# Transposed post-attention activations for the shared experts: a DRAM round trip in place of repeated PE transposes, with the last projection block's schedule rebalanced

A Trainium2 kernel in raw Bass, reviewed for correctness before it was run.

## The reference

~~~python
import numpy as np
import jax
import jax.numpy as jnp
def _softmax(x, axis=-1):
    return jax.nn.softmax(x, axis=axis)
def _gelu(x):
    return jax.nn.gelu(x, approximate=True)
def _silu(x):
    return jax.nn.silu(x)
def _sigmoid(x):
    return jax.nn.sigmoid(x)
def _layernorm(x, axis=-1, eps=1e-05):
    m = jnp.mean(x, axis=axis, keepdims=True)
    v = jnp.var(x, axis=axis, keepdims=True)
    return (x - m) / jnp.sqrt(v + eps)
def _scatter_add(tgt, idx, src, axis=0):
    return tgt.at[idx].add(src)
def _segment_sum(src, seg, n):
    return jax.ops.segment_sum(src, seg, n)
kernel_name = 'mk_seq_postln_d1_jaxref_r4_426656'
def setup_inputs(seed: int=0):
    np.random.seed(seed)
    _w = jnp.asarray
    def _L0_attn_setup():
        import jax, jax.numpy as jnp
        import numpy as np
        from jax import lax
        H = 16
        MB = 16
        LR = 1.0
        ROPE_BASE = 10000.0
        LN_EPS = 1e-05
        def _rotate_half(u):
            u1, u2 = jnp.split(u, 2, axis=-1)
            return jnp.concatenate([-u2, u1], axis=-1)
        key = jax.random.key(seed)
        ks = jax.random.split(key, 4)
        B, S, D = (4, 1024, 512)
        x = jax.random.normal(ks[0], (B, S, D), dtype=jnp.float32)
        scale = 1.0 / np.sqrt(D)
        Wk = jax.random.normal(ks[1], (D, D), dtype=jnp.float32) * scale
        Wv = jax.random.normal(ks[2], (D, D), dtype=jnp.float32) * scale
        Wo = jax.random.normal(ks[3], (D, D), dtype=jnp.float32) * scale
        ln_gamma = jnp.ones((D,), dtype=jnp.float32)
        ln_beta = jnp.zeros((D,), dtype=jnp.float32)
        return {'x': x, 'Wk': Wk, 'Wv': Wv, 'Wo': Wo, 'ln_gamma': ln_gamma, 'ln_beta': ln_beta}
    _L0_attn_in = _L0_attn_setup()
    def _L0_ffn_setup():
        import jax, jax.numpy as jnp
        import numpy as np
        H = 512
        E = 8
        TOPK = 2
        I_MOE = 256
        I_SH = 1024
        def _silu_and_mul(gu):
            g, u = jnp.split(gu, 2, axis=-1)
            return jax.nn.silu(g) * u
        key = jax.random.key(seed)
        ks = jax.random.split(key, 6)
        s = lambda *sh: 1.0 / np.sqrt(sh[-2])
        hidden_states = jax.random.normal(ks[0], (2, 256, H), dtype=jnp.float32)
        w_gate = jax.random.normal(ks[1], (H, E), dtype=jnp.float32) * (1.0 / np.sqrt(H))
        w_gate_up = jax.random.normal(ks[2], (E, H, 2 * I_MOE), dtype=jnp.float32) * (1.0 / np.sqrt(H))
        w_down = jax.random.normal(ks[3], (E, I_MOE, H), dtype=jnp.float32) * (1.0 / np.sqrt(I_MOE))
        w_sh_gate_up = jax.random.normal(ks[4], (H, 2 * I_SH), dtype=jnp.float32) * (1.0 / np.sqrt(H))
        w_sh_down = jax.random.normal(ks[5], (I_SH, H), dtype=jnp.float32) * (1.0 / np.sqrt(I_SH))
        return {'hidden_states': hidden_states, 'w_gate': w_gate, 'w_gate_up': w_gate_up, 'w_down': w_down, 'w_sh_gate_up': w_sh_gate_up, 'w_sh_down': w_sh_down}
    _L0_ffn_in = _L0_ffn_setup()
    _d = {'L0_attn_x': _L0_attn_in['x'], 'L0_attn_Wk': _L0_attn_in['Wk'], 'L0_attn_Wv': _L0_attn_in['Wv'], 'L0_attn_Wo': _L0_attn_in['Wo'], 'L0_attn_ln_gamma': _L0_attn_in['ln_gamma'], 'L0_attn_ln_beta': _L0_attn_in['ln_beta'], 'L0_ffn_w_gate': _L0_ffn_in['w_gate'], 'L0_ffn_w_gate_up': _L0_ffn_in['w_gate_up'], 'L0_ffn_w_down': _L0_ffn_in['w_down'], 'L0_ffn_w_sh_gate_up': _L0_ffn_in['w_sh_gate_up'], 'L0_ffn_w_sh_down': _L0_ffn_in['w_sh_down']}
    _x0 = _d['L0_attn_x']
    _d['L0_attn_x'] = jax.random.normal(jax.random.fold_in(jax.random.key(seed), 1), (4, 512, 512), dtype=_x0.dtype)
    del _x0
    return _d
def reference(L0_attn_x, L0_attn_Wk, L0_attn_Wv, L0_attn_Wo, L0_attn_ln_gamma, L0_attn_ln_beta, L0_ffn_w_gate, L0_ffn_w_gate_up, L0_ffn_w_down, L0_ffn_w_sh_gate_up, L0_ffn_w_sh_down):
    def _L0_attn_ref(x, Wk, Wv, Wo, ln_gamma, ln_beta):
        import jax, jax.numpy as jnp
        import numpy as np
        from jax import lax
        H = 16
        MB = 16
        LR = 1.0
        ROPE_BASE = 10000.0
        LN_EPS = 1e-05
        def _rotate_half(u):
            u1, u2 = jnp.split(u, 2, axis=-1)
            return jnp.concatenate([-u2, u1], axis=-1)
        B, S, Dm = x.shape
        Dh = Dm // H
        k = (x @ Wk.T).reshape(B, S, H, Dh).transpose(0, 2, 1, 3)
        v = (x @ Wv.T).reshape(B, S, H, Dh).transpose(0, 2, 1, 3)
        inv_freq = 1.0 / ROPE_BASE ** (jnp.arange(0, Dh, 2, dtype=jnp.float32) / Dh)
        t = jnp.arange(S, dtype=jnp.float32)
        freqs = t[:, None] * inv_freq[None, :]
        emb = jnp.concatenate([freqs, freqs], axis=-1)
        cos, sin = (jnp.cos(emb), jnp.sin(emb))
        k = k * cos + _rotate_half(k) * sin
        nmb = S // MB
        k_c = k.reshape(B, H, nmb, MB, Dh).transpose(2, 0, 1, 3, 4)
        v_c = v.reshape(B, H, nmb, MB, Dh).transpose(2, 0, 1, 3, 4)
        W0 = jnp.broadcast_to(jnp.eye(Dh, dtype=x.dtype), (B, H, Dh, Dh))
        inv_n = 2.0 / (MB * Dh)
        def step(W, kv):
            kc, vc = kv
            z = jnp.einsum('bhsd,bhde->bhse', kc, W)
            grad = jnp.einsum('bhsd,bhse->bhde', kc, (z - vc) * inv_n)
            return (W - LR * grad, z)
        _, zs = lax.scan(step, W0, (k_c, v_c))
        out = zs.transpose(1, 2, 0, 3, 4).reshape(B, H, S, Dh)
        out = out.transpose(0, 2, 1, 3).reshape(B, S, Dm)
        mu = jnp.mean(out, axis=-1, keepdims=True)
        var = jnp.var(out, axis=-1, keepdims=True)
        out = (out - mu) * lax.rsqrt(var + LN_EPS) * ln_gamma + ln_beta
        return out @ Wo.T
    def _L0_ffn_ref(hidden_states, w_gate, w_gate_up, w_down, w_sh_gate_up, w_sh_down):
        import jax, jax.numpy as jnp
        import numpy as np
        H = 512
        E = 8
        TOPK = 2
        I_MOE = 256
        I_SH = 1024
        def _silu_and_mul(gu):
            g, u = jnp.split(gu, 2, axis=-1)
            return jax.nn.silu(g) * u
        orig_shape = hidden_states.shape
        x = hidden_states.reshape(-1, orig_shape[-1])
        router_logits = x @ w_gate
        probs = jax.nn.softmax(router_logits, axis=-1)
        topk_w, topk_ids = jax.lax.top_k(probs, TOPK)
        topk_w = topk_w / jnp.sum(topk_w, axis=-1, keepdims=True)
        combine = jnp.sum(topk_w[..., None] * jax.nn.one_hot(topk_ids, E, dtype=x.dtype), axis=1)
        gu = jnp.einsum('th,ehf->etf', x, w_gate_up)
        act = _silu_and_mul(gu)
        eo = jnp.einsum('eti,eih->eth', act, w_down)
        routed = jnp.einsum('te,eth->th', combine, eo)
        shared = _silu_and_mul(x @ w_sh_gate_up) @ w_sh_down
        return (routed + shared).reshape(orig_shape)
    x = L0_attn_x
    x = _layernorm(x + _L0_attn_ref(x, L0_attn_Wk, L0_attn_Wv, L0_attn_Wo, L0_attn_ln_gamma, L0_attn_ln_beta), axis=-1)
    x = _layernorm(x + _L0_ffn_ref(x, L0_ffn_w_gate, L0_ffn_w_gate_up, L0_ffn_w_down, L0_ffn_w_sh_gate_up, L0_ffn_w_sh_down), axis=-1)
    return x
_drawn_inputs = setup_inputs
def setup_inputs(seed=0):
    import zlib
    import numpy as np
    out = dict(_drawn_inputs(seed))
    spreads = {'L0_attn_ln_gamma': (1.0, 0.2), 'L0_attn_ln_beta': (0.0, 0.1)}
    factors = {}
    for name, (base, spread) in spreads.items():
        noise = np.random.default_rng([zlib.crc32(name.encode()), seed]).standard_normal(out[name].shape)
        drawn = base * np.exp(spread * noise) if base else spread * noise
        out[name] = jnp.asarray(drawn.astype(out[name].dtype))
    for name, factor in factors.items():
        out[name] = (out[name] * factor).astype(out[name].dtype)
    return out
~~~

## The kernel before

This version passed the check below.

Parts that the change does not touch are left out, as marked.

~~~python
from contextlib import ExitStack
import numpy as np
import concourse.bass as bass
from concourse import mybir
F32 = mybir.dt.float32
F32R = mybir.dt.float32r
ALU = mybir.AluOpType
ACT = mybir.ActivationFunctionType
AX = mybir.AxisListType.X
NT = 16
NB = 4
EPS = 1e-5
RT = 23
FULL = 16
SLOTS = FULL * 256 + (RT - FULL) * 128
COLS = SLOTS // 128
ORDER = [0, 1, 16, 2, 3, 17, 4, 5, 18, 6, 7, 19, 8, 9, 20, 10, 11, 21, 12, 13, 22, 14, 15]
UNITS = (0, 2, 4, 1, 6, 3, 5, 7)
HALVES = (2, 1, 2, 0, 2, 1, 1, 0, 2, 1, 1, 0, 2, 1, 0, 0)
OPENING = (1, 1, 0, 1, 2, 1, 2, 0, 2, 1, 2, 0, 2, 1, 0, 0)
WARM = 10
SCAN, DRAIN = (2.6, 1.3, 1.9, 0.6), 2.3
CHAIN, DOWN, TURN = 1.3, 1.3, 0.4
class Queue:
    def __init__(self, sem):
        self.sem, self.count, self.items, self.seen = sem, 0, [], {}
    def wait(self, *tokens):
        for t in tokens:
            if t is None:
                continue
            sem, value = t
            if self.seen.get(id(sem), 0) < value:
                self.seen[id(sem)] = value
                self.items.append(("w", sem, value))
    def op(self, fn, *tokens, inc=True):
        self.wait(*tokens)
        self.items.append(("i", fn, self.sem if inc else None, 1))
        if inc:
            self.count += 1
            return (self.sem, self.count)
        return None
    def dma(self, out, in_, stream, *tokens):
        self.wait(*tokens)
        stream.count += 16
        self.items.append(("i", lambda e: e.dma_start(out, in_), stream.sem, 16))
        return (stream.sem, stream.count)
    def play(self, eng):
        for it in self.items:
            if it[0] == "w":
                eng.wait_ge(it[1], it[2])
            else:
                ins = it[1](eng)
                if it[2] is not None:
                    ins.then_inc(it[2], it[3])
class Stream:
    def __init__(self, sem):
        self.sem, self.count = sem, 0
def program(nc, xT, xtok, wkT, wvT, woT, gam, bet, wg, wgu, wd, wsgu, wsd, cosd, sind, maskd, negid, identd, lowd, constd, upd, out):
    ctx = ExitStack()
    with ctx:
        def sem(name):
            return ctx.enter_context(nc.semaphore(name))
        def sb(stack, name, shape, dt=F32):
            return stack.enter_context(nc.sbuf_tensor(name, [128] + shape, dt))
        PE, DV, AC, PO, SP = (Queue(sem(n)) for n in ("s_pe", "s_dve", "s_act", "s_pool", "s_sp"))
        bank = [ctx.enter_context(nc.psum_tensor(f"bank{i}", [128, 512], F32)) for i in range(8)]
# ... lines 67 to 71 left out
        mv = sb(ctx, "mv", [4, 2])
        rstd = sb(ctx, "rstd", [4, 2])
        eid = ctx.enter_context(nc.sbuf_tensor("eid", [128, RT], mybir.dt.int32))
        sb(ctx, "padh", [88])
        x1 = sb(ctx, "x1", [NT, 512])
        RAW = sb(ctx, "RAW", [2, 4096])
        GH = sb(ctx, "GH", [2, 4, 512], F32R)
        GL = sb(ctx, "GL", [2, 4, 512], F32R)
        xh = sb(ctx, "xh", [4, 512], F32R)
        xl = sb(ctx, "xl", [4, 512], F32R)
        d_const = Stream(sem("d_const"))
        x1d = nc.dram_tensor("x1d", (2048, 512), F32, kind="Internal").ap()
        yd = nc.dram_tensor("yd", (SLOTS, 512), F32, kind="Internal").ap()
        d_x1d = [Stream(sem(f"d_x1d{k}")) for k in range(NB)]
        items = [("sh", n) for n in range(4)] + [("ex", j) for j in ORDER] + [("sh", n) for n in range(4)]
        d_raw = [Stream(sem("d_raw0")), Stream(sem("d_raw1"))]
        gloaded, dloaded, gdone_, ddone_, gused, dused = {}, {}, {}, {}, {}, {}
        d_rawd = [Stream(sem("d_rawd0")), Stream(sem("d_rawd1"))]
        eid_tok = [None]
        graw = RAW[:, :, 0:2048].rearrange("p a (k n) -> p a k n", k=4)
        draw = RAW[:, :, 2048:3072].rearrange("p a (k n) -> p a k n", k=2)
        DH = xh[:].rearrange("p (a k) n -> p a k n", a=2)
        DL = xl[:].rearrange("p (a k) n -> p a k n", a=2)
        def chunked(ap):
            return ap.rearrange("(k p) n -> p k n", p=128)
        def rawp(w):
            return w % 2 if w > 1 else 0
        def load_g(w, dst, s):
            n = items[w][1]
            SP.dma(dst[:, :, 0:256], chunked(wsgu[:, n * 256:n * 256 + 256]), s)
            gloaded[w] = SP.dma(dst[:, :, 256:512], chunked(wsgu[:, 1024 + n * 256:1280 + n * 256]), s)
        def load_d(w):
            n, p = items[w][1], rawp(w)
            dloaded[w] = SP.dma(draw[:, p, :, :], chunked(wsd[n * 256:n * 256 + 256, :]), d_rawd[p])
        which = {}
        def load_gate(w):
            kind, n = items[w]
            p = rawp(w)
            SP.wait(*(scan_done[3] if w == 3 else gdone_[{2: 1}.get(w, w - 2)]))
            if kind == "sh":
                load_g(w, graw[:, p, :, :], d_raw[p])
            else:
                SP.wait(eid_tok[0])
                s = d_raw[p]
                s.count += 16
                def gate(e):
                    which[w] = e.value_load(eid[0:1, n:n + 1], min_val=0, max_val=7)
                    return e.dma_start(graw[:, p, :, :], wgu[bass.ds(which[w], 1), :, :].rearrange("a (k p) n -> p (a k) n", p=128))
                SP.items.append(("i", gate, s.sem, 16))
                gloaded[w] = (s.sem, s.count)
        def load_down(w):
            kind, n = items[w]
            p = rawp(w)
            SP.wait(*(scan_done[3] if w == 3 else ddone_[{2: 1}.get(w, w - 2)]))
            if kind == "sh":
                load_d(w)
# ... lines 128 to 136 left out
        def split_g(w, ks=(0, 2)):
# ... lines 138 to 142 left out
            gdone_[w] = out
        def halves_of(w, k):
            return gdone_[w][0:2] if k < 2 else gdone_[w][2:4]
        def split_d(w):
# ... lines 147 to 160 left out
        def low_g0(k, a):
            b = DV.op(lambda e: e.tensor_tensor(GL[:, 0, k:k + 2, :], xr[:, k:k + 2, :], GH[:, 0, k:k + 2, :].bitcast(F32), ALU.subtract),
                      a, gloaded[0], a_last[0])
            gdone_[0] = gdone_.get(0, ()) + (a, b)
        def split(hi, lo, src, *tokens, free=(), rest=DV):
            a = AC.op(lambda e: e.activation(hi, src, ACT.Copy), *tokens, *free)
            b = rest.op(lambda e: e.tensor_tensor(lo, src, hi.bitcast(F32), ALU.subtract), a, *tokens, *free)
# ... lines 168 to 173 left out
        WH, WL = GH, GL
        KK = RAW[:].rearrange("p a (b n) -> p a b n", b=2)
        vst1 = part(pa, "late", "vst1", [8, 256])
        r = part(pa, "late", "r", [2, 2, 512])
        OH = part(pa, "late", "OH", [4, 512], F32R)
        OL = part(pa, "late", "OL", [4, 512], F32R)
# ... lines 180 to 187 left out
        W = [part(pa, "late", "WA", [256]), part(pa, "late", "WB", [256])]
# ... lines 189 to 207 left out
        RH = part(ctx, "first", "RH", [2, 4, 256], F32R)
        RL = part(ctx, "first", "RL", [2, 4, 256], F32R)
# ... lines 210 to 222 left out
        WW = sb(ctx, "WW", [2, NT])
        SI = ctx.enter_context(nc.sbuf_tensor("SI", [128, 2, NT], mybir.dt.uint32))
        SB = ctx.enter_context(nc.sbuf_tensor("SB", [128, 2, 2, NT], mybir.dt.uint32))
        idxu = ctx.enter_context(nc.sbuf_tensor("idxu", [128, COLS + 1], mybir.dt.uint32))
# ... lines 227 to 233 left out
        XH, XL = (XH0, XH1), (XL0, XL1)
# ... lines 235 to 322 left out
        def arrange(q, u, b, t):
# ... lines 324 to 328 left out
            if j == 0:
                kb, shb, tb_, f = rope_bufs[hg % 2 if q == 0 else 0]
                a = AC.op(lambda e: e.activation(kb, bank[b][:], ACT.Copy), t, *f)
                free[b] = (a,)
                def v4(ap):
                    return ap.rearrange("p (n b s) -> p n b s", n=8, b=4)
                def tab(ap):
                    v = ap[:, q * 128:q * 128 + 128].rearrange("p (n s) -> p n s", n=8)
                    return v.unsqueeze(2).to_broadcast([128, 8, 4, 16])
# ... lines 338 to 458 left out
        def t_one(i):
            b = 6
            for g in range(4):
                t = PE.op(lambda e, g=g: e.transpose(bank[b][:, g * 128:g * 128 + 128], zT[:, g * 128:g * 128 + 128], ident[:]),
                          state["zT"], *free[b], inc=(g == 3))
            state["T1"] = t
        def hi_z(i):
            state["oh"] = AC.op(lambda e: e.activation(oh[:].rearrange("p a b -> p (a b)"), zT[:], ACT.Copy), state["zT"], state.get("WO"))
        def stats_one(i):
            state["ol"] = DV.op(lambda e: e.tensor_tensor(ol[:].rearrange("p a b -> p (a b)"), zT[:], oh[:].rearrange("p a b -> p (a b)").bitcast(F32), ALU.subtract),
                                state["oh"], state["zT"], state.get("WO"))
            state["n1"] = norm_stats(bank[6][:], state["T1"], 0)
            free[6] = ((DV.sem, DV.count),)
        def fetch_x(i):
            xtok_in[i] = SP.dma(x1[:, i, :], xtok[i * 128:i * 128 + 128, :], d_xt[i % 2], state.get(("xb", i - 2)), *(t_wos if i >= 12 else ()))
        xtok_in = {}
        def residual(i):
            state["xb", i] = PO.op(lambda e: e.tensor_tensor(x1[:, i, :], x1[:, i, :], bias[:], ALU.add), xtok_in[i], t_bias[0])
        def t_wo_(i):
            b = 7
            n = 0
            for k in range(4):
                for aa, ww in ((oh, OH), (oh, OL), (ol, OH)):
                    n += 1
                    t = PE.op(lambda e, k=k, aa=aa, ww=ww, n=n: e.matmul(bank[b][:], aa[:, k, :], ww[:, k, :], start=(n == 1), stop=(n == 12)),
                              state["oh"], state["ol"], *t_wos, *free[b], inc=(n == 12))
            state["WO"] = t
        def stats_two(i):
            a = DV.op(lambda e: e.scalar_tensor_tensor(out=x1[:, i, :], in0=bank[7][:], scalar=rstd[:, 0, 1:2], in1=x1[:, i, :],
                                                       op0=ALU.mult, op1=ALU.add), state["WO"], state["n1"], state["xb", i])
            free[7] = (a,)
            n2 = norm_stats(x1[:, i, :], a, 1)
            state["n2"] = PO.op(lambda e: e.tensor_scalar(mv[:, 1, 1:2], mv[:, 1, 0:1], rstd[:, 1, 1:2], -1.0, ALU.mult, ALU.mult), n2)
        def norm_two(i):
            state["x1"] = AC.op(lambda e: e.activation(x1[:, i, :], x1[:, i, :], ACT.Identity, bias=mv[:, 1, 1:2], scale=rstd[:, 1, 1:2]),
                                state["n2"])
            mvfree[1] = state["x1"]
            x1done[i] = state["x1"]
            t_x1d[i // 4] = SP.dma(x1d[i * 128:i * 128 + 128, :], x1[:, i, :], d_x1d[i // 4], state["x1"])
        x1done, t_x1d = {}, {}
        def t_three(i):
            b = 7
            for g in range(4):
                t = PE.op(lambda e, g=g: e.transpose(bank[b][:, g * 128:g * 128 + 128], x1[:, i, g * 128:g * 128 + 128], ident[:]),
                          x1done[i], *free[b], inc=(g == 3))
            a = AC.op(lambda e: e.activation(x1f[:].rearrange("p a b -> p (a b)"), bank[b][:], ACT.Copy), t, state.get("R"))
            free[b] = (a,)
            state["x1f"] = a
        def router(i):
            b = 6
            for k in range(4):
                t = PE.op(lambda e, k=k: e.matmul(bank[b][:, 0:8], x1f[:, k, :], wgs[:, k, :], start=(k == 0), stop=(k == 3)),
                          state["x1f"], t_c2, *free[b], inc=(k == 3))
            state["R"] = t
            state["lg"] = AC.op(lambda e: e.activation(logits[:, i, :], bank[b][:, 0:8], ACT.Copy), t)
            free[b] = (state["lg"],)
        early = []
        xfree = [None, None]
        xtok_ = {}
        def turn_x(i, base=4):
            b, h, c = base + i % 2, (i // 4) % 2, (i % 4) * 128
            for g in range(4):
                t = PE.op(lambda e, g=g: e.transpose(bank[b][:, g * 128:g * 128 + 128], x1[:, i, g * 128:g * 128 + 128], ident[:]),
                          x1done[i], *free[b], inc=(g == 3))
            free[b] = split(XH[h][:, :, c:c + 128], XL[h][:, :, c:c + 128], bank[b][:].rearrange("p (a b) -> p a b", a=4), t, free=(xfree[h], *(ready[3] if i < 4 else ()), *(scan_done[3] if h and i < 8 else ())))
            xtok_[i] = free[b]
        adone, ahp, acc_tok = {}, {}, {}
        sgfree = [None, None]
        lastdown = [None, None]
        turns = {"g": 0, "a": 0, "scan over": False, "A over": False}
        def act_part(bg, bu, w, cols, tg, tu, hi, lo, fr):
            a = AC.op(lambda e: e.activation(sg[:, w, 0:cols], bank[bg][:, 0:cols], ACT.Silu), tg, sgfree[w])
            free[bg] = (a,)
            m = DV.op(lambda e: e.tensor_tensor(sg[:, w, 0:cols], sg[:, w, 0:cols], bank[bu][:, 0:cols], ALU.mult), a, tu)
            free[bu] = (m,)
            s = split(hi, lo, sg[:, w, 0:cols], m, free=(*fr, *early))
            sgfree[w] = s[1]
            return s
        def gate_up_steps(w, q):
            p, ap, h = w % 2, turns["a"] % 2, q % 2
            turns["a"] += 1
            ahp[w, q] = ap
            out = ()
            for fc in range(2):
                toks = []
                g2 = turns["g"] % 2
                turns["g"] += 1
                pair = ((0, 1), (2, 3))[g2] if turns["scan over"] else (4, 5)
                for half in range(2):
                    b = pair[half]
                    n = 0
                    for k in range(4):
                        c = half * 256 + fc * 128
                        for wt, xx in ((GH, XH), (GH, XL), (GL, XH)):
                            n += 1
                            t = PE.op(lambda e, b=b, k=k, c=c, wt=wt, xx=xx, n=n: e.matmul(
                                bank[b][:], wt[:, p, k, c:c + 128], xx[h][:, k, :], start=(n == 1), stop=(n == 12)),
                                *free[b], *halves_of(w, k), *(t2 for i in range(4 * q, 4 * q + 4) for t2 in xtok_[i]), inc=(n == 12))
                        if k == 1:
                            yield CHAIN
                    toks.append(t)
                    if half == 0:
                        yield CHAIN
                out += act_part(*pair, g2, 512, toks[0], toks[1], ah[:, ap, fc, :], al[:, ap, fc, :], (lastdown[ap],))
                adone[w, q] = out
                gused[w] = t
                if items[w][1] == 3:
                    xfree[h] = t
                yield CHAIN
        def down_steps(w, q):
            p, ap = w % 2, ahp[w, q]
            for j in range(4):
                i = 4 * q + j
                b = 4 + j if turns["A over"] else 4 + j % 2
                n = 0
                for k in range(2):
                    for aa, ww in ((ah, DH), (ah, DL), (al, DH)):
                        n += 1
                        t = PE.op(lambda e, b=b, k=k, j=j, aa=aa, ww=ww, n=n: e.matmul(
                            bank[b][:], aa[:, ap, k, j * 128:j * 128 + 128], ww[:, p, k, :], start=(n == 1), stop=(n == 6)),
                            *adone[w, q], *ddone_[w], *free[b], inc=(n == 6))
                d = DV.op(lambda e, b=b, i=i: e.tensor_tensor(x1[:, i, :], bank[b][:], x1[:, i, :], ALU.add),
                          t, acc_tok.get(i), xtok_[i][1], t_x1d[i // 4])
                acc_tok[i] = d
                free[b] = (d,)
                lastdown[ap] = t
                dused[w] = t
                yield DOWN
        def gate_up(w, q):
            for _ in gate_up_steps(w, q):
                extra()
        def down(w, q):
            for _ in down_steps(w, q):
                pass
        STAGES = [(3, False, fetch_x), (3, False, out_rows), (4, False, zt), (5, True, t_one), (5, False, hi_z), (6, False, residual),
                  (6, False, stats_one), (7, True, t_wo_), (8, False, stats_two),
                  (9, False, norm_two), (10, True, t_three), (11, True, router)]
        later = []
        def split_x(q, k, tok):
            a = AC.op(lambda e: e.activation(xh[:, k, :], xr[:, k, :], ACT.Copy), tok, last_unit[0])
            def rest():
                b = (PO if q == 1 and k < 2 else DV).op(lambda e: e.tensor_tensor(xl[:, k, :], xr[:, k, :], xh[:, k, :].bitcast(F32), ALU.subtract),
                                                       a, tok, last_unit[0])
                xs[q, k] = (a, b)
            if q == 1 and k >= 2:
                later.append(rest)
            else:
                rest()
        def slot(n):
            q, loc = n // 16, n % 16
            if n == 48:
                early[:] = [(Q.sem, Q.count) for Q in (PE, DV, AC, PO)]
            todo = [(pe, fn, (n - d) // 4) for d, pe, fn in STAGES
                    if (n - d) % 4 == 0 and 0 <= (n - d) // 4 < NT]
            for pe, fn, i in todo:
                if not pe:
                    fn(i)
            later[:] = [more for more in [fn() for fn in later] if more]
            if q + 1 < NB:
                if loc == 3 and q + 2 < NB:
                    xraw[q + 2] = SP.dma(xr[:], chunked(xT[:, (q + 2) * 512:(q + 2) * 512 + 512]), d_x, *(t for k in range(4) for t in xs[q + 1, k]))
            if n == 44:
                turn_x(0, base=6)
                turn_x(1, base=6)
            for pe, fn, i in todo:
                if pe:
                    fn(i)
            if n == 45:
                turn_x(3, base=6)
            if n == 46:
                turn_x(2, base=6)
            if n == 36:
                AC.op(lambda e: e.activation(rstd[:, 3, 0:1], mhalf[:], ACT.Silu), t_mh)
            if q + 1 < NB:
                for _ in range((HALVES if q else OPENING)[loc]):
                    halves[0] += 1
                    at, second = divmod(halves[0] - 1, 2)
                    at %= 8
                    u = UNITS[at] if q == 2 else at
                    last_proj[0] = products(q + 1, u, 4 + at % 2, (2, 3) if second else (0, 1))
                    if second:
                        a_last[u % 2] = last_proj[0]
                        later.append(arrange(q + 1, u, 4 + at % 2, last_proj[0]))
            if loc >= 14 and q + 2 < NB:
                last_unit[0] = last_proj[0]
                for k in (0, 1) if loc == 14 else (2, 3):
                    split_x(q + 2, k, xraw[q + 2])
            if n == 2:
# ... lines 647 to 658 left out
            if n in (41, 42):
                g0 = high_g0(2 * (n - 41))
                later.append(lambda: low_g0(2 * (n - 41), g0))
            if n == 48:
                SP.wait(*scan_done[2])
                load_d(0)
                load_g(1, graw[:, 0, :, :], d_raw[0])
# ... lines 666 to 669 left out
            if n in (51, 52):
                g1 = high_g1(2 * (n - 51))
                later.append(lambda: low_g1(2 * (n - 51), g1))
            if n == 55:
                split_d(1)
                load(2)
            if n == 64:
# ... lines 677 to 679 left out
                for i in range(4, 8):
                    turn_x(i, base=i // 2 % 2 * 2)
                load(3)
            if n == LAST:
                ends[:] = [(Q.sem, Q.count) for Q in (PE, DV, AC, PO)]
            budget[0] += FILL.get(n, 0)
            while budget[0] > 0:
                budget[0] -= next(fill)
        def shared_01():
            yield from gate_up_steps(0, 0)
            yield from gate_up_steps(1, 0)
            yield from down_steps(0, 0)
            yield from down_steps(1, 0)
            yield from gate_up_steps(0, 1)
            split_g(2)
            yield from gate_up_steps(1, 1)
            yield from down_steps(0, 1)
            split_d(2)
            split_g(3)
            yield from gate_up_steps(2, 0)
            yield from down_steps(1, 1)
            split_d(3)
            yield from gate_up_steps(2, 1)
            yield from down_steps(2, 0)
            yield from gate_up_steps(3, 0)
            yield from down_steps(2, 1)
            for n, cost in enumerate(gate_up_steps(3, 1)):
                if n % 2:
                    turn_x(8 + n // 2, base=6)
                yield cost
        LAST = 4 * NT - 4 + STAGES[-1][0]
        FILL = {n: SCAN[n % 4] for n in range(47, 64)}
        FILL.update({n: DRAIN for n in range(64, LAST + 1)})
        budget = [0.0]
        fill = shared_01()
        ends = []
        last_unit, halves = [None], [0]
        xraw = {1: SP.dma(xr[:], chunked(xT[:, 512:1024]), d_x, *(t for k in range(4) for t in xs[0, k]))}
        last_unit[0] = tu[7]
        later.extend([a4, a6])
        for k in range(4):
            split_x(1, k, xraw[1])
        wo_sum("bias", wob, t_wob, 0, PO)
        later.append(lambda: wo_sum("mean", wor, t_wosc, 2, DV))
        for n in range(LAST + 1):
            step, half = n // 2, n % 2
# ... lines 726 to 734 left out
        turns["A over"] = True
        d_xg = [Stream(sem("d_xg0")), Stream(sem("d_xg1"))]
        d_ya = [Stream(sem("d_ya0")), Stream(sem("d_ya1"))]
        d_out = Stream(sem("d_out"))
        for Q in (DV, AC, PO, SP):
            Q.wait(*ends)
        t_c3 = SP.dma(cst[:], constd, d_c2)
        t_c3 = SP.dma(ups[:], upd, d_c2)
        wtoks = {}
        def bc(ap):
            return ap.unsqueeze(2).to_broadcast([128, NT, 8])
        def routing():
            a = DV.op(lambda e: e.tensor_reduce(red[:, 0, :], logits[:], AX, ALU.max))
            a = DV.op(lambda e: e.tensor_tensor(pr[:], logits[:], bc(red[:, 0, :]), ALU.subtract), a)
            a = AC.op(lambda e: e.activation(ex[:], pr[:], ACT.Exp), a)
            yield 0
            a = DV.op(lambda e: e.tensor_reduce(red[:, 1, :], ex[:], AX, ALU.add), a)
# ... lines 752 to 826 left out
            yield 0
            def per(ap):
                return ap.unsqueeze(1).to_broadcast([128, NT, 8])
            x = DV.op(lambda e: e.tensor_tensor(incl[:], incl[:], tot[:], ALU.subtract), s1)
# ... lines 831 to 866 left out
            for j in range(2):
                if j:
                    yield 0
                for i in range(NT):
                    t = PE.op(lambda e, i=i, j=j: e.matmul(bank[4][:, 0:COLS + 1], oneh[j][:, i, :], onec[:, j, i, :],
                                                           start=(i == 0 and j == 0), stop=(i == NT - 1 and j == 1)),
                              cc, th[j], *free[4], inc=(i == NT - 1 and j == 1))
            wtoks["idx"] = DV.op(lambda e: e.tensor_copy(idxu[:], bank[4][:, 0:COLS + 1]), t)
            free[4] = (wtoks["idx"],)
            for j in range(2):
                gather(j)
        def strips(j):
            n = ORDER[j]
            return (2 * n, 2) if n < FULL else (FULL + n, 1)
        gtok = {}
        xgfree = [None, None]
        def gather(j):
            PO.wait(wtoks["idx"], *t_x1d.values(), xgfree[j % 2])
            s = d_xg[j % 2]
            first, count = strips(j)
            for h in range(count):
                s.count += 16
                PO.items.append(("i", lambda e, h=h: e.indirect_dma_start(
                    xg[:, j % 2, h, :], None, x1d, bass.IndirectOffsetOnAxis(ap=idxu[:, first + h:first + h + 1], axis=0)), s.sem, 16))
            gtok[j] = (s.sem, s.count)
        route = routing()
        pull, pause = [True], [0]
        def extra():
            if pause[0]:
                pause[0] -= 1
            elif pull[0]:
                steps = next(route, None)
                pull[0], pause[0] = steps is not None, steps or 0
        for cost in fill:
            budget[0] -= cost
            while budget[0] < 0:
                budget[0] += 2 * CHAIN
                extra()
        while pull[0]:
            extra()
        for n, _ in enumerate(down_steps(3, 0)):
            if n % 2:
                turn_x(12 + n // 2, base=0)
        load(4)
        load(5)
        split_g(4)
        load_gate(6)
        rdone_, ydone = {}, {}
        def turn_r(j):
            p = j % 2
            toks = []
            for h in range(strips(j)[1]):
                b = 4 + h
                for g in range(4):
                    t = PE.op(lambda e, g=g, h=h, b=b: e.transpose(bank[b][:, g * 128:g * 128 + 128], xg[:, p, h, g * 128:g * 128 + 128], ident[:]),
                              gtok[j], *free[b], inc=(g == 3))
                free[b] = split(RH[:, p, :, h * 128:h * 128 + 128], RL[:, p, :, h * 128:h * 128 + 128],
                                bank[b][:].rearrange("p (a b) -> p a b", a=4), t, free=(rfree[p],))
                toks += list(free[b])
# ... lines 926 to 930 left out
        def gate_up_r(j):
# ... lines 932 to 934 left out
            for fc in range(2):
                toks = []
                for half in range(2):
                    b = 2 * fc + half
                    n = 0
                    for k in range(4):
                        c = half * 256 + fc * 128
                        for wt, xx in ((GH, RH), (GH, RL), (GL, RH)):
                            n += 1
                            t = PE.op(lambda e, b=b, k=k, c=c, wt=wt, xx=xx, n=n: e.matmul(
                                bank[b][:, 0:256], wt[:, pw, k, c:c + 128], xx[:, p, k, :], start=(n == 1), stop=(n == 12)),
                                *free[b], *halves_of(w, k), *rdone_[j], inc=(n == 12))
                    toks.append(t)
                out += act_part(2 * fc, 2 * fc + 1, fc, 256, toks[0], toks[1], ah[:, p, fc, 0:256], al[:, p, fc, 0:256], (lastdown[p],))
            rfree[p] = t
            gused[w] = t
            adone[w] = out
        def gate_up_s(j):
# ... lines 953 to 955 left out
            for k in range(4):
                for xx, wt in ((RH, GH), (RH, GL), (RL, GH)):
                    n += 1
                    t = PE.op(lambda e, k=k, wt=wt, xx=xx, n=n: e.matmul(
                        bank[0][:], xx[:, p, k, 0:128], wt[:, pw, k, :], start=(n == 1), stop=(n == 12)),
                        *free[0], *halves_of(w, k), *rdone_[j], inc=(n == 12))
            rfree[p] = t
            gused[w] = t
            a = AC.op(lambda e: e.activation(sg[:, 0, 0:256], bank[0][:, 0:256], ACT.Silu), t, sgfree[0])
            m = DV.op(lambda e: e.tensor_tensor(sg[:, 0, 0:256], sg[:, 0, 0:256], bank[0][:, 256:512], ALU.mult), a, t)
            free[0] = (m,)
            return m
        def turn_s(j, m):
            w, p = 4 + j, j % 2
            for g in range(2):
                t = PE.op(lambda e, g=g: e.transpose(bank[2][:, g * 128:g * 128 + 128], sg[:, 0, g * 128:g * 128 + 128], ident[:]),
                          m, *free[2], inc=(g == 1))
            sgfree[0] = t
            free[2] = split(ah[:, p, :, 0:128], al[:, p, :, 0:128], bank[2][:, 0:256].rearrange("p (a b) -> p a b", a=2), t, free=(lastdown[p],))
            adone[w] = free[2]
        def down_r(j):
            w, p = 4 + j, j % 2
            pw = w % 2
            ys = []
            first, count = strips(j)
            for h in range(count):
                b = 6 + h
                n = 0
                for k in range(2):
                    for aa, ww in ((ah, DH), (ah, DL), (al, DH)):
                        n += 1
                        t = PE.op(lambda e, b=b, k=k, h=h, aa=aa, ww=ww, n=n: e.matmul(
                            bank[b][:], aa[:, p, k, h * 128:h * 128 + 128], ww[:, pw, k, :], start=(n == 1), stop=(n == 6)),
                            *adone[w], *ddone_[w], *free[b], inc=(n == 6))
                yslot = 2 * (j % 2) + h
                yv = RAW[:, j % 2, 3072 + 512 * h:3584 + 512 * h]
                a = AC.op(lambda e, b=b, yv=yv: e.activation(yv, bank[b][:], ACT.Copy), t, yfree.get(yslot))
                free[b] = (a,)
                s = (first + h) * 128
                yfree[yslot] = SP.dma(yd[s:s + 128, :], yv, d_yy[yslot], a)
            lastdown[p] = t
            dused[w] = t
        yfree = {}
        d_yy = [Stream(sem(f"d_y{k}")) for k in range(4)]
        for n, _ in enumerate(down_steps(3, 1)):
            if n % 2:
                turn_x(14 + n // 2, base=0)
            if n == 2:
                turn_r(0)
        split_d(4)
        for j in range(RT + 1):
            if j < RT:
                load_down(j + 6)
                if j + 1 < RT:
                    turn_r(j + 1)
                turn = None
                if ORDER[j] < FULL:
                    split_g(j + 5)
                    gate_up_r(j)
# ... lines 1015 to 1023 left out
            if j < RT:
                split_d(j + 5)
        t_y = tuple((s.sem, s.count) for s in d_yy)
        ytok = {}
        def fetch(i):
            p = i % 2
            PO.wait(wtoks["SI"], yfree2[p], *t_y)
            s = d_ya[p]
            for j in range(2):
                s.count += 16
                PO.items.append(("i", lambda e, j=j: e.indirect_dma_start(
                    xg[:, p, j, :], None, yd, bass.IndirectOffsetOnAxis(ap=SI[:, j, i:i + 1], axis=0)), s.sem, 16))
            ytok[i] = (s.sem, s.count)
        def join(i):
            p = i % 2
            a = acc_tok.get(i)
            for j in range(2):
                a = DV.op(lambda e, j=j: e.scalar_tensor_tensor(out=x1[:, i, :], in0=xg[:, p, j, :], scalar=WW[:, j, i:i + 1], in1=x1[:, i, :],
                                                               op0=ALU.mult, op1=ALU.add), ytok[i], a, wtoks["WW"], xtok_[i][1], t_x1d[i // 4])
            acc_tok[i] = a
            yfree2[p] = a
            if i + 2 < NT:
                fetch(i + 2)
        def finish(i):
            s = i % 4
            t = norm_stats(x1[:, i, :], acc_tok[i], s)
            m = PO.op(lambda e: e.tensor_scalar(mv[:, s, 1:2], mv[:, s, 0:1], rstd[:, s, 1:2], -1.0, ALU.mult, ALU.mult), t)
            def scale():
                f = AC.op(lambda e: e.activation(x1[:, i, :], x1[:, i, :], ACT.Identity, bias=mv[:, s, 1:2], scale=rstd[:, s, 1:2]), m)
                mvfree[s] = f
                last_out[0] = SP.dma(out[i * 128:i * 128 + 128, :], x1[:, i, :], d_out, f)
            pending.append(scale)
        pending, last_out = [], [None]
        def scale_pending(keep=0):
# ... lines 1058 to 1061 left out
        fetch(1)
        base = 4 + RT
        seq = [(base + n, q) for n, q in ((0, 2), (0, 3), (1, 2), (1, 3), (2, 2), (3, 2), (2, 3), (3, 3))]
        jobs = {1: (join, 0), 2: (join, 4), 3: (finish, 0), 4: (join, 8), 5: (join, 12), 6: (finish, 4), 7: (finish, 8)}
        for n, (w, q) in enumerate(seq):
            for step, _ in enumerate(gate_up_steps(w, q)):
                if step % 2 == 0:
                    scale_pending()
                    if n in jobs:
                        jobs[n][0](jobs[n][1] + step // 2)
            if n:
                down(*seq[n - 1])
            if n == 0:
                split_g(base + 1)
                split_d(base + 1)
                load_down(base + 2)
                load(base + 3)
            if n in (1, 3):
                split_g(base + 2 + n // 2)
            if n in (2, 4):
                split_d(base + 1 + n // 2)
        for i, _ in zip(range(12, 16), down_steps(*seq[-1])):
            finish(i)
# ... lines 1085 to 1103 left out
def constants():
# ... lines 1105 to 1113 left out
    low = np.tile((np.arange(8)[None, :] < np.arange(8)[:, None]).astype(np.float32).reshape(1, 64), (128, 1))
    return {"cos": np.tile(cos, (4, 1)), "sin": np.tile(sin, (4, 1)), "mask": mask, "negi": negi,
            "ident": np.eye(128, dtype=np.float32), "low": low,
            "const": np.concatenate([np.tile(256.0 * np.arange(8) + 128.0, (128, 1)), np.tile(256.0 * np.arange(8), (128, 1)),
                                     np.tile([n if n < FULL else FULL + (n - FULL) // 2 for n in range(RT)], (128, 1)), np.tile(np.arange(RT), (128, 1)),
                                     np.arange(NT)[None, :] * 128 + rows[:, None], np.tile(np.arange(128), (128, 1))], 1).astype(np.float32),
            "up": np.concatenate([(rows[:, None] < rows[None, :]), np.ones((128, 128))], 1).astype(np.float32)}
def kernel(**inputs):
# ... lines 1122 to 1139 left out
    for name, a in arrays:
        a = np.ascontiguousarray(a)
        given[f"in_{name}"] = a
        args.append(nc.dram_tensor(f"in_{name}", a.shape, mybir.dt.from_np(a.dtype), kind="ExternalInput").ap())
    args.append(nc.dram_tensor("out_x", (2048, 512), F32, kind="ExternalOutput").ap())
# ... lines 1145 to 1148 left out
~~~

## The change

The router stage already produces the transposed, normalised activations in `x1f`. This version stores them to a DRAM scratch `x1td` for blocks 0, 2 and 3, and later loads a whole 512-token block straight into `XL`. ScalarE then writes the high part to `XH` and VectorE subtracts in place to leave the low part, so the second set of PE transposes and their PSUM banks are saved. Block 1 keeps the PE path, and the projection halves of the last block are spread over one more slot (`CLOSING`).

~~~diff
--- before.py
+++ after.py
@@ -17,8 +17,9 @@
 ORDER = [0, 1, 16, 2, 3, 17, 4, 5, 18, 6, 7, 19, 8, 9, 20, 10, 11, 21, 12, 13, 22, 14, 15]
 UNITS = (0, 2, 4, 1, 6, 3, 5, 7)
 HALVES = (2, 1, 2, 0, 2, 1, 1, 0, 2, 1, 1, 0, 2, 1, 0, 0)
 OPENING = (1, 1, 0, 1, 2, 1, 2, 0, 2, 1, 2, 0, 2, 1, 0, 0)
+CLOSING = (2, 1, 2, 0, 2, 1, 1, 0, 2, 1, 1, 0, 1, 1, 1, 0)
 WARM = 10
 SCAN, DRAIN = (2.6, 1.3, 1.9, 0.6), 2.3
 CHAIN, DOWN, TURN = 1.3, 1.3, 0.4
 class Queue:
@@ -80,8 +81,11 @@
         xh = sb(ctx, "xh", [4, 512], F32R)
         xl = sb(ctx, "xl", [4, 512], F32R)
         d_const = Stream(sem("d_const"))
         x1d = nc.dram_tensor("x1d", (2048, 512), F32, kind="Internal").ap()
+        x1td = nc.dram_tensor("x1td", (512, 2048), F32, kind="Internal").ap()
+        d_x1t = [Stream(sem(f"d_x1t{k}")) for k in range(NB)]
+        d_xr = [Stream(sem("d_xr0")), Stream(sem("d_xr1"))]
         yd = nc.dram_tensor("yd", (SLOTS, 512), F32, kind="Internal").ap()
         d_x1d = [Stream(sem(f"d_x1d{k}")) for k in range(NB)]
         items = [("sh", n) for n in range(4)] + [("ex", j) for j in ORDER] + [("sh", n) for n in range(4)]
         d_raw = [Stream(sem("d_raw0")), Stream(sem("d_raw1"))]
@@ -500,11 +504,14 @@
             b = 7
             for g in range(4):
                 t = PE.op(lambda e, g=g: e.transpose(bank[b][:, g * 128:g * 128 + 128], x1[:, i, g * 128:g * 128 + 128], ident[:]),
                           x1done[i], *free[b], inc=(g == 3))
-            a = AC.op(lambda e: e.activation(x1f[:].rearrange("p a b -> p (a b)"), bank[b][:], ACT.Copy), t, state.get("R"))
+            a = AC.op(lambda e: e.activation(x1f[:].rearrange("p a b -> p (a b)"), bank[b][:], ACT.Copy), t, state.get("R"), state.get("x1t"))
             free[b] = (a,)
             state["x1f"] = a
+            xread[i] = t
+            if i // 4 != 1:
+                state["x1t"] = SP.dma(chunked(x1td[:, i * 128:i * 128 + 128]), x1f[:], d_x1t[i // 4], a)
         def router(i):
             b = 6
             for k in range(4):
                 t = PE.op(lambda e, k=k: e.matmul(bank[b][:, 0:8], x1f[:, k, :], wgs[:, k, :], start=(k == 0), stop=(k == 3)),
@@ -513,16 +520,30 @@
             state["lg"] = AC.op(lambda e: e.activation(logits[:, i, :], bank[b][:, 0:8], ACT.Copy), t)
             free[b] = (state["lg"],)
         early = []
         xfree = [None, None]
-        xtok_ = {}
+        xtok_, xread, xloaded = {}, {}, {}
+        def load_x(q):
+            h = q % 2
+            s = d_x1t[q]
+            xloaded[q] = SP.dma(XL[h][:].bitcast(F32), chunked(x1td[:, q * 512:q * 512 + 512]), d_xr[h],
+                                (s.sem, s.count), xfree[h], *(ready[3] if q == 0 else ()))
+        def high_x(q, k):
+            h = q % 2
+            return AC.op(lambda e: e.activation(XH[h][:, k, :], XL[h][:, k, :].bitcast(F32), ACT.Copy), xloaded[q])
+        def low_x(q, k, a):
+            h = q % 2
+            b = DV.op(lambda e: e.tensor_tensor(XL[h][:, k, :], XL[h][:, k, :].bitcast(F32), XH[h][:, k, :].bitcast(F32), ALU.subtract), a, xloaded[q])
+            xtok_[q, k] = (a, b)
         def turn_x(i, base=4):
             b, h, c = base + i % 2, (i // 4) % 2, (i % 4) * 128
             for g in range(4):
                 t = PE.op(lambda e, g=g: e.transpose(bank[b][:, g * 128:g * 128 + 128], x1[:, i, g * 128:g * 128 + 128], ident[:]),
                           x1done[i], *free[b], inc=(g == 3))
-            free[b] = split(XH[h][:, :, c:c + 128], XL[h][:, :, c:c + 128], bank[b][:].rearrange("p (a b) -> p a b", a=4), t, free=(xfree[h], *(ready[3] if i < 4 else ()), *(scan_done[3] if h and i < 8 else ())))
-            xtok_[i] = free[b]
+            free[b] = split(XH[h][:, :, c:c + 128], XL[h][:, :, c:c + 128], bank[b][:].rearrange("p (a b) -> p a b", a=4), t, free=(xfree[h], *scan_done[3]))
+            xread[i] = t
+            for k in range(4):
+                xtok_[1, k] = xtok_.get((1, k), ()) + free[b]
         adone, ahp, acc_tok = {}, {}, {}
         sgfree = [None, None]
         lastdown = [None, None]
         turns = {"g": 0, "a": 0, "scan over": False, "A over": False}
@@ -552,9 +573,9 @@
                         for wt, xx in ((GH, XH), (GH, XL), (GL, XH)):
                             n += 1
                             t = PE.op(lambda e, b=b, k=k, c=c, wt=wt, xx=xx, n=n: e.matmul(
                                 bank[b][:], wt[:, p, k, c:c + 128], xx[h][:, k, :], start=(n == 1), stop=(n == 12)),
-                                *free[b], *halves_of(w, k), *(t2 for i in range(4 * q, 4 * q + 4) for t2 in xtok_[i]), inc=(n == 12))
+                                *free[b], *halves_of(w, k), *xtok_[q, k], inc=(n == 12))
                         if k == 1:
                             yield CHAIN
                     toks.append(t)
                     if half == 0:
@@ -577,9 +598,9 @@
                         t = PE.op(lambda e, b=b, k=k, j=j, aa=aa, ww=ww, n=n: e.matmul(
                             bank[b][:], aa[:, ap, k, j * 128:j * 128 + 128], ww[:, p, k, :], start=(n == 1), stop=(n == 6)),
                             *adone[w, q], *ddone_[w], *free[b], inc=(n == 6))
                 d = DV.op(lambda e, b=b, i=i: e.tensor_tensor(x1[:, i, :], bank[b][:], x1[:, i, :], ALU.add),
-                          t, acc_tok.get(i), xtok_[i][1], t_x1d[i // 4])
+                          t, acc_tok.get(i), xread[i], t_x1d[i // 4])
                 acc_tok[i] = d
                 free[b] = (d,)
                 lastdown[ap] = t
                 dused[w] = t
@@ -616,22 +637,20 @@
             later[:] = [more for more in [fn() for fn in later] if more]
             if q + 1 < NB:
                 if loc == 3 and q + 2 < NB:
                     xraw[q + 2] = SP.dma(xr[:], chunked(xT[:, (q + 2) * 512:(q + 2) * 512 + 512]), d_x, *(t for k in range(4) for t in xs[q + 1, k]))
-            if n == 44:
-                turn_x(0, base=6)
-                turn_x(1, base=6)
+            if n == 43:
+                load_x(0)
             for pe, fn, i in todo:
                 if pe:
                     fn(i)
-            if n == 45:
-                turn_x(3, base=6)
-            if n == 46:
-                turn_x(2, base=6)
+            if n in (45, 46):
+                x0 = [(k, high_x(0, k)) for k in (2 * (n - 45), 2 * (n - 45) + 1)]
+                later.append(lambda: [low_x(0, k, a) for k, a in x0] and None)
             if n == 36:
                 AC.op(lambda e: e.activation(rstd[:, 3, 0:1], mhalf[:], ACT.Silu), t_mh)
             if q + 1 < NB:
-                for _ in range((HALVES if q else OPENING)[loc]):
+                for _ in range((OPENING, HALVES, CLOSING)[q][loc]):
                     halves[0] += 1
                     at, second = divmod(halves[0] - 1, 2)
                     at %= 8
                     u = UNITS[at] if q == 2 else at
@@ -701,13 +720,15 @@
             split_d(3)
             yield from gate_up_steps(2, 1)
             yield from down_steps(2, 0)
             yield from gate_up_steps(3, 0)
+            load_x(2)
             yield from down_steps(2, 1)
             for n, cost in enumerate(gate_up_steps(3, 1)):
                 if n % 2:
-                    turn_x(8 + n // 2, base=6)
+                    low_x(2, n // 2, high_x(2, n // 2))
                 yield cost
+            load_x(3)
         LAST = 4 * NT - 4 + STAGES[-1][0]
         FILL = {n: SCAN[n % 4] for n in range(47, 64)}
         FILL.update({n: DRAIN for n in range(64, LAST + 1)})
         budget = [0.0]
@@ -903,11 +924,9 @@
                 budget[0] += 2 * CHAIN
                 extra()
         while pull[0]:
             extra()
-        for n, _ in enumerate(down_steps(3, 0)):
-            if n % 2:
-                turn_x(12 + n // 2, base=0)
+        down(3, 0)
         load(4)
         load(5)
         split_g(4)
         load_gate(6)
@@ -997,10 +1016,9 @@
             dused[w] = t
         yfree = {}
         d_yy = [Stream(sem(f"d_y{k}")) for k in range(4)]
         for n, _ in enumerate(down_steps(3, 1)):
-            if n % 2:
-                turn_x(14 + n // 2, base=0)
+            low_x(3, n, high_x(3, n))
             if n == 2:
                 turn_r(0)
         split_d(4)
         for j in range(RT + 1):
@@ -1038,9 +1056,9 @@
             p = i % 2
             a = acc_tok.get(i)
             for j in range(2):
                 a = DV.op(lambda e, j=j: e.scalar_tensor_tensor(out=x1[:, i, :], in0=xg[:, p, j, :], scalar=WW[:, j, i:i + 1], in1=x1[:, i, :],
-                                                               op0=ALU.mult, op1=ALU.add), ytok[i], a, wtoks["WW"], xtok_[i][1], t_x1d[i // 4])
+                                                               op0=ALU.mult, op1=ALU.add), ytok[i], a, wtoks["WW"], xread[i], t_x1d[i // 4])
             acc_tok[i] = a
             yfree2[p] = a
             if i + 2 < NT:
                 fetch(i + 2)
~~~

## The check

The check is the build for the chip, then a run in the instruction-level simulator with its race detector on. The run must end, and the outputs must be finite and agree with the reference within bounds. The ways it can end:

A. it passes
B. a data race: two accesses to the same memory (SBUF, PSUM or DRAM) that nothing orders, a PSUM bank conflict among them
C. a semaphore race: a wait that different increments can meet, or an increment or clear that is not ordered with a wait and can change what the wait sees
D. deadlock or hang: instructions wait on each other for ever, whether the build finds the cycle, the simulator stops, or the run times out
E. NaN or inf turns up in an output or on the way
F. wrong values: finite, but they differ from the reference by more than the check allows
G. a read of memory that was never written or still holds another tile's data, or an access out of bounds
H. the build refuses the kernel: no space, an operand or instruction that the hardware rules do not allow, or a check of the builder such as low-precision accumulation
I. the chip stops the program with an error

## The review, before the run

**Layout and values: safe.** `x1f[p, g, t]` is `x1[t, g*128+p]`. `chunked(x1td[:, i*128:...])` puts it at row `g*128+p`, and `load_x` reads back `[128, 4, 512]` with the same chunking. Only the columns of block 1 stay unwritten, and they are never read. The load goes through `.bitcast(F32)`, so HWDGE does no cast. `low_x` works in place on equal addresses, with `XH` already written.

**Store and load counts: safe.** Each of `d_x1t[0]`, `[2]` and `[3]` receives four stores, 64 in all.
- `t_three(3)` is at n=22, before `load_x(0)` at n=43.
- The fill budget up to LAST=71 is 26.2 + 18.4 = 44.6. The generator has spent 41.6 at the end of `gate_up_steps(0, 1)`, so `load_x(2)` and `load_x(3)` come after the loop, when both counts are 64.
- Store i+1 follows an activation that waited on `state.get("x1t")`, so no two stores on one stream are in flight together.
- `d_xr[0]` goes to 16, then 32, with the second load behind `xfree[0]`.

**XH/XL reuse: safe between blocks.** `load_x(2)` waits for the last PE read in `gate_up_steps(3, 0)`, and `load_x(3)` for that in `(3, 1)`. `high_x` inherits this through `xloaded[q]`. All four k of each block are made: odd n of 8 yields for block 2, n=0..3 of `down_steps` for block 3. Block 0's low parts are recorded by the `later` pass of n=47, before the first fill step.

**x1 updates: safe.** `xread[i]` is the PE read in `t_three`, replaced by that in `turn_x` for i=4..7. The DRAM copy is still covered by `t_x1d`.

**CLOSING: probably safe.** It sums to 16, like `HALVES`. The last unit moves from n=45 to n=46. Its remaining stages then run at n=47, and at n=48 if there are two. The `early` snapshot is taken at n=48 before `later` runs, so a second stage would escape it.

**load_x(0) at n=43: probably safe.** It relies on `ready[3]` one slot earlier than the old code. The last K unit (6) completes at half 10, n=40. The single rope buffer is reused every two slots (n=32, 34, 36), so the rope stages should be recorded by n=42.

**Deadlock:** every wait names something recorded earlier, so recording order is a valid execution order.

**Build:** six more semaphores and one DRAM tensor are small. A plain F32 write into an F32R tensor that matmul later reads could meet a builder rule.

**Least trusted: the last reader of `x1f` at the phase change.** Previously `x1f` was last read by the router's matmuls. Now a DMA reads it too: `SP.dma(chunked(x1td[...]), x1f[:], d_x1t[i // 4], a)`. The stores up to i=14 are closed by the next `x1f` activation. The store of i=15, recorded at n=70, has no such successor.

The hand-over is `ends[:] = [(Q.sem, Q.count) for Q in (PE, DV, AC, PO)]`, followed by waits on DV, AC, PO and SP. It covers the activation that precedes the store, but not the store's own completion on `d_x1t[3]`. The first wait for 64 there is in `load_x(3)`, at the end of the fill.

Before that wait, SP issues the `cst` and `ups` loads, DV and AC write the routing buffers, and gathers may fill `xg`. Both DMAs are issued by SP, and the Trainium skill's "DMA: Bandwidth & Descriptors" says that only the completion semaphore gives an order.

Those buffers wait for `ends`, which suggests that they reuse attention-phase memory. SBUF is tight, with about 112 KiB held by `x1`, `RAW`, `GH`, `GL`, `xh` and `xl` alone. If `x1f` lies under one that DV or AC writes, that write races with the DMA read. If it is permanent, nothing breaks. Its allocation is not shown, so this suspicion stays open.

Chances: A 0.40, B 0.45, C 0.02, D 0.02, E 0.01, F 0.02, G 0.02, H 0.05, I 0.01.

Forecast: B

## The result

The version failed with a data race.

~~~text
RaceCondition: Single-core race (core 0)
WRITE(pr) without proper synchronization with prior op READ(x1f) that updates d_x1t3 to 64, but this WRITE only waited on d_x1t3 >= 48. The prior op is SDMA packets on HWDGE queue of SP (qSPDynamicHW) engines 0,1,2,3,4,5,6,7,8,9,10,11,12,13,14,15 (#82 on engine 0).
Prior Instruction I-214 :  SP DMACopy wait:S[s_act]>=336 out=[dt.float32@x1td_set+1920:[[2048, 128], [262144, 4], [1, 128]]] in=[dt.float32@x1f_set:[[512, 128], [128, 4], [1, 128]]] queue=qSPDynamicHW mode=Copy oob_is_err=True cce_op=AluOpType.bypass single_packet=False ant_dge_precooked=True  update:S[d_x1t3]+=16
Current Instruction I-7581 : DVE TensorTensor wait:S[s_dve]>=310 out=[dt.float32@pr_set:[[128, 128], [1, 128]]] in=[dt.float32@logits_set:[[128, 128], [1, 128]], dt.float32@red_set:[[48, 128], [1, 16], [0, 8]]] op=AluOpType.subtract  update:S[s_dve]++1
~~~

## The repair

A later version passed the same check. Against the failing version:

~~~diff
--- before.py
+++ after.py
@@ -752,19 +752,19 @@
                 else:
                     for h in (0, 1):
                         scan_g(step, h)
             slot(n)
         turns["A over"] = True
         d_xg = [Stream(sem("d_xg0")), Stream(sem("d_xg1"))]
         d_ya = [Stream(sem("d_ya0")), Stream(sem("d_ya1"))]
         d_out = Stream(sem("d_out"))
         for Q in (DV, AC, PO, SP):
-            Q.wait(*ends)
+            Q.wait(*ends, state["x1t"])
         t_c3 = SP.dma(cst[:], constd, d_c2)
         t_c3 = SP.dma(ups[:], upd, d_c2)
         wtoks = {}
         def bc(ap):
             return ap.unsqueeze(2).to_broadcast([128, NT, 8])
         def routing():
             a = DV.op(lambda e: e.tensor_reduce(red[:, 0, :], logits[:], AX, ALU.max))
             a = DV.op(lambda e: e.tensor_tensor(pr[:], logits[:], bc(red[:, 0, :]), ALU.subtract), a)
             a = AC.op(lambda e: e.activation(ex[:], pr[:], ACT.Exp), a)
~~~

## Why

**The fault.** The change gives `x1f` a new reader. `t_three` now ends with `state["x1t"] = SP.dma(chunked(x1td[:, i * 128:i * 128 + 128]), x1f[:], d_x1t[i // 4], a)`, a DMA that reads `x1f` and finishes at a time of its own. Before, the last reader of `x1f` was the router's matmul on PE.

The hand-over to the next phase was left as it was. `ends[:] = [(Q.sem, Q.count) for Q in (PE, DV, AC, PO)]` records engine counts only, and `Q.wait(*ends)` makes DV, AC, PO and SP wait for those. A DMA counts on its `Stream`, so no token of `d_x1t` is in `ends`; a store is covered there only where a counted instruction has waited for it.

**The arithmetic.** `t_three(i)` runs at n = 4i + 10, so i = 15 falls at n = 70, and `LAST` is 60 + 11 = 71. The stores of i = 12, 13, 14 and 15 use `d_x1t[3]` and bring it to 16, 32, 48 and 64.

- The tool's prior instruction writes `x1td_set+1920`. Since 1920 = 15 × 128, it is the store of i = 15, the one "that updates d_x1t3 to 64".
- The `x1f` activation of i = 15 waits on `state.get("x1t")`, which is the store of i = 14 at 48. DV waits for AC's count through `ends`, so DV inherits 48. This matches "only waited on d_x1t3 >= 48".
- The store of i = 15 has no following `x1f` activation that would wait for 64.

The next phase then starts `routing()`. Its first operation reduces `logits` into `red`. Its second writes `pr[:]` with `logits[:]` and `ALU.subtract`, which is the tool's current instruction. The report of WRITE(`pr`) against READ(`x1f`) means that the two tensors share bytes.

The first wait for 64 on `d_x1t[3]` in the code belongs to `load_x(3)`, issued on SP at the end of the fill. What DV can inherit from that wait, through `low_x(3, ...)` or through loads that SP issues later, comes after the write of `pr`. The store's read of `x1f` and the write of `pr` therefore have no order.

**The repair.** One line changes: `Q.wait(*ends, state["x1t"])`. The loop over n has ended by then, so `state["x1t"]` is the token of the i = 15 store, (`d_x1t[3]`, 64). DV now waits for the full completion of the DMA that reads `x1f` before it writes `pr`.

This is a cure: it adds the missing order and hides nothing from the checker. The stores of blocks 0 and 2, and the earlier ones of block 3, were already closed by the next `x1f` activation, so one token is enough. The rest of the change, such as `CLOSING`, `load_x`, `high_x`/`low_x` and `xread`, is untouched by the repair, and the repaired version passed.

**Not settled.** The same line makes AC, PO and SP wait as well. Whether each of them writes memory under `x1f` is not shown. No run of a version in which only DV waits is shown. That DV's 48 arrives through AC's count follows from the code and is not spelled out by the tool.

## On a chip

It could do harm on a chip: the DMA may read `x1f` after VectorE has put `pr` there, which would put wrong values into columns of `x1td` for tokens 1920 to 2047, and those feed the shared experts through `load_x(3)`. The Trainium skill's "DMA: Bandwidth & Descriptors" says that only the full completion increment shows that a transfer has finished, and nothing in the code waits for it before the write. How often the write would win is not shown.

## The review in hindsight

The review forecast B and named the place the tool reports. The deciding step was to ask, for the new DMA reader of `x1f`, which later instruction waits for each store. It found "The store of i=15, recorded at n=70, has no such successor", and then that `ends` "covers the activation that precedes the store, but not the store's own completion on `d_x1t[3]`".

It also placed the first wait for 64 correctly, in `load_x(3)`, and saw that DV writes the routing buffers before that.

It gave B only 0.45 because the allocation of `x1f` is among the lines left out. The wait on `ends` before the routing was rightly read as a sign that the memory is used again, and the tool's pairing of `pr` with `x1f` bears that out.

The two places called "probably safe", `CLOSING` and `load_x(0)` at n=43, did stay quiet: the repaired version passed without touching them.

## What to carry to other kernels

When a change gives a buffer a new reader, and above all a DMA, find every hand-over after which that memory may be reused and check that the new reader's own completion is in it. A snapshot of engine counts does not by itself cover a DMA: check that a counted instruction has waited for that DMA. Where a loop reuses a buffer and each use is closed by a wait in the next one, look at the last trip, which has no next. Waiting for the instruction that precedes a DMA is not waiting for the DMA.
